# Token-norm statistics taken from the transposed rows in PSUM, with the row copy to SBUF ordered behind them

A Trainium2 kernel in raw Bass, reviewed for correctness before it was run.

## The reference

~~~python
import numpy as np
import jax
import jax.numpy as jnp
def _softmax(x, axis=-1):
    return jax.nn.softmax(x, axis=axis)
def _gelu(x):
    return jax.nn.gelu(x, approximate=True)
def _silu(x):
    return jax.nn.silu(x)
def _sigmoid(x):
    return jax.nn.sigmoid(x)
def _layernorm(x, axis=-1, eps=1e-05):
    m = jnp.mean(x, axis=axis, keepdims=True)
    v = jnp.var(x, axis=axis, keepdims=True)
    return (x - m) / jnp.sqrt(v + eps)
def _scatter_add(tgt, idx, src, axis=0):
    return tgt.at[idx].add(src)
def _segment_sum(src, seg, n):
    return jax.ops.segment_sum(src, seg, n)
kernel_name = 'mk_metaformer_d1_conv_nhwc512_r4_15d77f'
def setup_inputs(seed: int=0):
    np.random.seed(seed)
    _w = jnp.asarray
    def _rec_inputs():
        import jax
        import jax.numpy as jnp
        _gk = jax.random.key(seed)
        x = -0.000125 + 0.9999 * jax.random.normal(jax.random.fold_in(_gk, 1), (16, 16, 16, 128), jnp.float32)
        return x
    x = _rec_inputs()
    def _L0_conv_setup():
        import jax, jax.numpy as jnp
        import numpy as np
        GROUPS = 8
        STRIDES = (1, 1)
        DILATION = (1, 1)
        key = jax.random.key(seed)
        k1, k2, k3 = jax.random.split(key, 3)
        inputs = jax.random.normal(k1, (16, 16, 16, 128), dtype=jnp.float32)
        kernel = jax.random.normal(k2, (3, 3, 128 // GROUPS, 128), dtype=jnp.float32) * 0.05
        bias = jax.random.normal(k3, (128,), dtype=jnp.float32) * 0.05
        return {'inputs': inputs, 'kernel': kernel, 'bias': bias}
    _L0_conv_all = _L0_conv_setup()
    _L0_conv_in = {k: v for k, v in _L0_conv_all.items() if k in ('kernel', 'bias')}
    del _L0_conv_all
    def _L0_ffn_setup():
        import jax, jax.numpy as jnp
        import numpy as np
        B, S, D, H, E, K = (2, 512, 128, 256, 8, 2)
        def _moe(x, router_w, w_gate, w_up, w_down):
            bsz, seq, d = x.shape
            flat = x.reshape(-1, d)
            logits = flat @ router_w.T
            topk_vals, topk_idx = jax.lax.top_k(logits, K)
            topk_w = jax.nn.softmax(topk_vals, axis=-1)
            s = flat.shape[0]
            dense_w = jnp.zeros((s, E), dtype=flat.dtype).at[jnp.arange(s)[:, None], topk_idx].add(topk_w)
            g = jnp.einsum('sd,edh->esh', flat, w_gate)
            u = jnp.einsum('sd,edh->esh', flat, w_up)
            y = jnp.einsum('esh,ehd->esd', jax.nn.silu(g) * u, w_down)
            out = jnp.einsum('esd,se->sd', y, dense_w)
            return out.reshape(bsz, seq, d)
        key = jax.random.key(seed)
        k1, k2, k3, k4, k5 = jax.random.split(key, 5)
        return {'x': jax.random.normal(k1, (B, S, D), dtype=jnp.float32), 'router_w': jax.random.normal(k2, (E, D), dtype=jnp.float32) * D ** (-0.5), 'w_gate': jax.random.normal(k3, (E, D, H), dtype=jnp.float32) * D ** (-0.5), 'w_up': jax.random.normal(k4, (E, D, H), dtype=jnp.float32) * D ** (-0.5), 'w_down': jax.random.normal(k5, (E, H, D), dtype=jnp.float32) * H ** (-0.5)}
    _L0_ffn_all = _L0_ffn_setup()
    _L0_ffn_in = {k: v for k, v in _L0_ffn_all.items() if k in ('router_w', 'w_gate', 'w_up', 'w_down')}
    del _L0_ffn_all
    return {'x': x, 'L0_conv_kernel': _L0_conv_in['kernel'], 'L0_conv_bias': _L0_conv_in['bias'], 'L0_ffn_router_w': _L0_ffn_in['router_w'], 'L0_ffn_w_gate': _L0_ffn_in['w_gate'], 'L0_ffn_w_up': _L0_ffn_in['w_up'], 'L0_ffn_w_down': _L0_ffn_in['w_down']}
def reference(x, L0_conv_kernel, L0_conv_bias, L0_ffn_router_w, L0_ffn_w_gate, L0_ffn_w_up, L0_ffn_w_down):
    import jax
    import jax.numpy as jnp
    def _L0_conv_ref(inputs, kernel, bias):
        import jax, jax.numpy as jnp
        import numpy as np
        GROUPS = 8
        STRIDES = (1, 1)
        DILATION = (1, 1)
        out = jax.lax.conv_general_dilated(inputs, kernel, window_strides=STRIDES, padding='SAME', rhs_dilation=DILATION, dimension_numbers=('NHWC', 'HWIO', 'NHWC'), feature_group_count=GROUPS)
        out = out + bias
        return jax.nn.relu(out)
    def _L0_ffn_ref(x, router_w, w_gate, w_up, w_down):
        import jax, jax.numpy as jnp
        import numpy as np
        B, S, D, H, E, K = (2, 512, 128, 256, 8, 2)
        def _moe(x, router_w, w_gate, w_up, w_down):
            bsz, seq, d = x.shape
            flat = x.reshape(-1, d)
            logits = flat @ router_w.T
            topk_vals, topk_idx = jax.lax.top_k(logits, K)
            topk_w = jax.nn.softmax(topk_vals, axis=-1)
            s = flat.shape[0]
            dense_w = jnp.zeros((s, E), dtype=flat.dtype).at[jnp.arange(s)[:, None], topk_idx].add(topk_w)
            g = jnp.einsum('sd,edh->esh', flat, w_gate)
            u = jnp.einsum('sd,edh->esh', flat, w_up)
            y = jnp.einsum('esh,ehd->esd', jax.nn.silu(g) * u, w_down)
            out = jnp.einsum('esd,se->sd', y, dense_w)
            return out.reshape(bsz, seq, d)
        return _moe(x, router_w, w_gate, w_up, w_down)
    def _gn(v, G=32, eps=1e-05):
        B_, H_, W_, C_ = v.shape
        g = v.reshape(B_, H_, W_, G, C_ // G)
        m = jnp.mean(g, axis=(1, 2, 4), keepdims=True)
        s = jnp.var(g, axis=(1, 2, 4), keepdims=True)
        return ((g - m) / jnp.sqrt(s + eps)).reshape(v.shape)
    def _ln_c(v, eps=1e-06):
        m = jnp.mean(v, axis=-1, keepdims=True)
        s = jnp.var(v, axis=-1, keepdims=True)
        return (v - m) / jnp.sqrt(s + eps)
    def _ln_t(v, eps=1e-05):
        m = jnp.mean(v, axis=-1, keepdims=True)
        s = jnp.var(v, axis=-1, keepdims=True)
        return (v - m) / jnp.sqrt(s + eps)
    def _to_tokens(v):
        B_, H_, W_, C_ = v.shape
        return v.reshape(B_, H_ * W_, C_)
    def _from_tokens(t, like):
        return t.reshape(like.shape)
    x = x + _L0_conv_ref(_ln_c(x), L0_conv_kernel, L0_conv_bias)
    t = _to_tokens(x)
    t = t + _L0_ffn_ref(_ln_t(t), L0_ffn_router_w, L0_ffn_w_gate, L0_ffn_w_up, L0_ffn_w_down)
    x = _from_tokens(t, x)
    return x
_drawn_inputs = setup_inputs
def setup_inputs(seed=0):
    import zlib
    import numpy as np
    out = dict(_drawn_inputs(seed))
    spreads = {}
    factors = {}
    for name, (base, spread) in spreads.items():
        noise = np.random.default_rng([zlib.crc32(name.encode()), seed]).standard_normal(out[name].shape)
        drawn = base * np.exp(spread * noise) if base else spread * noise
        out[name] = jnp.asarray(drawn.astype(out[name].dtype))
    for name, factor in factors.items():
        out[name] = (out[name] * factor).astype(out[name].dtype)
    return out
~~~

## The kernel before

This version passed the check below.

Parts that the change does not touch are left out, as marked.

~~~python
from contextlib import ExitStack
import numpy as np
import concourse.bass as bass
from concourse import mybir
ALU = mybir.AluOpType
ACT = mybir.ActivationFunctionType
AX = mybir.AxisListType
F32 = mybir.dt.float32
F32R = mybir.dt.float32r
BF16 = mybir.dt.bfloat16
U32 = mybir.dt.uint32
I32 = mybir.dt.int32
P = 128
IMG, HH, WW = 2, 16, 16
PAIRS = HH // 2
N = IMG * HH * WW
TT = N // P
CHUNKS = 8
TOK = CHUNKS * N
E = 8
H = 256
GROUPS = 8
GC = P // GROUPS
CH = 2
HC = P // CH
HG = GROUPS // CH
BANDS = 2 * 3
EPS_CONV, EPS_FFN = 1e-6, 1e-5
BATCHES = [(n, n + 1) for n in range(CHUNKS)]
LAST = len(BATCHES) - 1
EARLY = 4
BATCH_OF = [b for b, (c0, c1) in enumerate(BATCHES) for _ in range(c0, c1)]
BT = TT
CAP = TOK + P
NULL = E * CAP
EARLY_TOK = BATCHES[EARLY][1] * N
T1 = -(-(EARLY_TOK - (E - 1) * (P - 1)) // P)
TILES = (TOK + (E - 1) * (P - 1)) // P
TA = TILES - T1
TILES += (T1 + TA + TILES) % 2
U1, U2, U3 = T1 // 2, (T1 + TA) // 2, (T1 + TA + TILES) // 2
UNITS = U3
TABLE_UNIT = U1 - 3
X_GROUPS = [(0, 1), (1, 2), (2, 4), (4, 6), (6, 8)]
META = P
RSTD, WA, WB, SLOT_A, SLOT_B, TOKEN = (META + i for i in range(6))
ROW_A = META + 6
ACC = ROW_A
ROW_B = ROW_A + P
WROW = 2 * 2 * H + 2 * P
RING = 8
NOWHERE = 1 << 20
ROUND = 12582912.0
def metaformer_moe(nc, x_rows, x_pairs, conv_k, conv_b, router, gate_up_w, down_w, out):
    zsa = nc.dram_tensor("zsa", [NULL + P, ROW_A], F32, kind="Internal").ap()
    zsb = nc.dram_tensor("zsb", [NULL + P, ROW_B], F32, kind="Internal").ap()
    with ExitStack() as ctx:
        def sb(name, shape, dt=F32):
            return ctx.enter_context(nc.sbuf_tensor(name, shape, dt))
        def sem(name):
            return ctx.enter_context(nc.semaphore(name))
# ... lines 62 to 82 left out
        pad = [sb(f"pad{b}", [P, CH * IMG, PAIRS + 1, WW + 2]) for b in range(2)]
        zr = sb("zr", [P, CHUNKS * TT, ROW_A])
        bn1, bn2 = sb("bn1", [P, CHUNKS * TT, 3]), sb("bn2", [P, CHUNKS * TT, 3])
        ve1, ve2 = sb("ve1", [P, CHUNKS * TT]), sb("ve2", [P, CHUNKS * TT])
# ... lines 87 to 119 left out
        def bank(name, cols=N):
            return ctx.enter_context(nc.psum_tensor(name, [P, cols], F32))
# ... lines 122 to 125 left out
        ps_conv = [ps_gu0[:, 0:N // CH], ps_gu0[:, N:N + N // CH]]
        ps_t = [ps_gu1[:, 0:N], ps_gu1[:, N:2 * N]]
        ps_gu = [ps_gu0[:], ps_gu1[:]]
        ps_y = [ps_y0[:], ps_y1[:]]
        ps_rw = ps_gu0[:, 0:CH * E]
        ps_table = ps_z[:, 2 * P:N]
        ps_c = [ps_t[0], ps_t[1], ps_h[:], ps_y1[:]] * 2
        ps_route = [(ps_h[:], ps_y1[:])[(b - LAST - 1) % 2] for b in range(len(BATCHES))]
        def logits_of(b):
# ... lines 135 to 158 left out
        xb_ready, conv_ready, t_ready = sem("xb_ready"), sem("conv_ready"), sem("t_ready")
        t_rows_ready, logits_ready, t_copied = sem("t_rows_ready"), sem("logits_ready"), sem("t_copied")
        bn2_ready, ve2_ready, rh_ready, rstd_written = (
            sem("bn2_ready"), sem("ve2_ready"), sem("rh_ready"), sem("rstd_written"))
        top_made, gap_made, ids_found, cab_ready, mask_ready, rank_ready = (
            sem("top_made"), sem("gap_made"), sem("ids_found"), sem("cab_ready"), sem("mask_ready"), sem("rank_ready"))
# ... lines 165 to 263 left out
        def _(pe):
# ... lines 265 to 303 left out
            def rows_and_logits(n):
                b = BATCH_OF[n]
                pe.wait_ge(t_ready, CH * n + 2)
                if n >= 2:
                    pe.wait_ge(t_copied, n - 1)
                else:
                    pe.wait_ge(w_lo_ready, n + 5)
                rows = ps_t[n % 2].rearrange("p (b k h c) -> p b k h c", b=IMG, k=2, h=CH)
                for i in range(IMG):
                    for h in range(CH):
                        last = nc.tensor.transpose(rows[:, i, :, h, :], xp[:, n, h, i * P:(i + 1) * P], ident[:])
                last.then_inc(t_rows_ready, 1)
                if n == 0:
                    pe.wait_ge(rwp_ready, 2)
# ... lines 318 to 403 left out
            centre(2)
            pe.wait_ge(ck_loaded[0], 16)
            pe.wait_ge(rwp_ready, 2)
            for n in range(CHUNKS):
                conv(n, 0)
                if n + 1 < CHUNKS:
                    transpose_x(n + 1)
                if n >= 2:
                    if n == 2:
                        pe.wait_ge(upper_ready, 1)
                        pe.wait_ge(consts_ready, 1)
                    rank(n - 2)
                if n >= 1:
                    rows_and_logits(n - 1)
                if n == 0:
                    centre(3)
                    pe.wait_ge(ck_loaded[1], 16)
                if n < CHUNKS - 1:
                    conv(n, 1)
                else:
                    conv(n, 1, range(0, 2))
                    table(0, entry1, 2, T1)
                    conv(n, 1, range(2, BANDS))
                if n == 0:
                    for e in range(4, E):
                        centre(e)
            keep_warm(ps_y0, 2)
            rows_and_logits(CHUNKS - 1)
            rank(LAST - 1)
            pe.wait_ge(w_lo_ready, E)
            pe.wait_ge(down_loaded, 16)
            pe.wait_ge(table_ready, 1)
            transpose_z(0)
            keep_warm(ps_y0, 2)
            at = {0: [expert_of(0, 0), expert_of(0, 1)]}
            for u in range(UNITS + 2):
                if u < UNITS:
                    if u == 0:
                        pe.wait_ge(t_ready, CH * CHUNKS)
                    if u == 1:
                        pe.wait_ge(t_copied, CHUNKS)
                    gate_up(u, 0, at[u])
                if u == 2:
                    rank(LAST)
                if u == UNITS - 1:
                    gate_up(u, 1, at[u])
                if u >= 2:
                    if u == 3:
                        pe.wait_ge(slots_ready, LAST + 1)
                    down(u - 2, at[u - 2])
                if u + 1 < UNITS:
                    if u == TABLE_UNIT + 1:
                        pe.wait_ge(table_ready, 2)
                    transpose_z(u + 1)
                if 1 <= u <= UNITS:
                    if u == 1:
                        pe.wait_ge(slots_ready, LAST)
                    transpose_h(u - 1)
                if u < UNITS - 1:
                    at[u + 1] = gate_up(u, 1, at[u])
                if u == TABLE_UNIT:
                    pe.wait_ge(z_hi_ready, u + 2)
                    pe.wait_ge(z_lo_ready, u + 2)
                    table(1, entry2, 5, TILES)
        @block.scalar
        def _(act):
            def normalise_x(n):
                group = [i for i, (c0, c1) in enumerate(X_GROUPS) if c0 <= n < c1][0]
                act.wait_ge(rstd1_ready, group + 1)
                if n >= 2:
                    act.wait_ge(xnT_ready, n - 1)
                out4 = xn[n % 2][:].rearrange("p (h b) (k c) -> p h b k c", h=CH, k=2)
                for t in range(TT):
                    i = n * TT + t
                    last = nc.scalar.activation(out4[:, :, t // 2, t % 2, :],
                                                xt[:, i, :].rearrange("p (h c) -> p h c", h=CH),
                                                ACT.Identity, bias=nmr1[:, i:i + 1], scale=rstd1[:, i:i + 1])
                last.then_inc(xn_ready, 1)
            def pads(n, which, done):
                rows, par = parities[which]
                nc.scalar.copy(pad[n % 2][rows, :, par:par + PAIRS, 1:1 + WW],
                               ps_x[n % 2][rows, :].rearrange(banded, q=CH * IMG, j=PAIRS)).then_inc(done, 1)
            def pad_both(n):
                act.wait_ge(xnT_ready, n + 1)
                if n >= 2:
                    act.wait_ge(conv_ready, CH * (n - 1))
                pads(n, 0, pad_even)
                if n >= 1:
                    pads(n, 1, pad_odd)
            def add_bias(n):
                act.wait_ge(xp_loaded[n], 16)
                for h in range(CH):
                    last = nc.scalar.activation(xp[:, n, h], xp[:, n, h], ACT.Identity, bias=bias[:, h:h + 1])
                last.then_inc(xb_ready, 1)
            def copy_rows(n):
                act.wait_ge(t_rows_ready, n + 1)
                nc.scalar.copy(zr[:, n * TT:(n + 1) * TT, 0:P], ps_t[n % 2].rearrange("p (t c) -> p t c", c=P)
                               ).then_inc(t_copied, 1)
            def weigh(b):
                c0, c1 = BATCHES[b]
                act.wait_ge(gap_ready, b + 1)
                if b >= 1:
                    act.wait_ge(w_ready, b)
                nc.scalar.activation(th[:], gap_n[:], ACT.Tanh).then_inc(th_ready, 1)
                act.wait_ge(rh_ready, b + 1)
                nc.scalar.activation(zr[:, c0 * TT:c1 * TT, RSTD], rh[:, c0 * TT:c1 * TT], ACT.Copy, scale=2.0
                                     ).then_inc(rstd_written, 1)
            def weight_heads(e):
                act.wait_ge(centred, e + 1)
                nc.scalar.copy(wall3[:, e, 0:2 * H], ps_c[e]).then_inc(w_hi_ready, 1)
            def router_blocks():
                act.wait_ge(rwc_ready, 1)
                act.wait_ge(rwp_zeroed, 1)
                for k, (rows, _) in enumerate(parities):
                    nc.scalar.copy(rwp[rows, :, k, :], ps_rw[rows, :].rearrange("p (h e) -> p h e", h=CH)
                                   ).then_inc(rwp_ready, 1)
            def z_heads(u):
                act.wait_ge(zT_ready, u + 1)
                if u >= 2:
                    act.wait_ge(gu_ready, 2 * u - 2)
                nc.scalar.copy(z_hi[u % 2][:].rearrange("p s c -> p (s c)"), ps_z[:, 0:2 * P]).then_inc(z_hi_ready, 1)
            def silu(u, s):
                act.wait_ge(gu_ready, 2 * u + s + 1)
                if u >= 2 and s == 0:
                    act.wait_ge(h_ready, u - 1)
                nc.scalar.activation(sg[u % 2][:, s, :], ps_gu[u % 2][:, s * N:s * N + H], ACT.Silu,
                                     scale=zt[:, u % RING, s, RSTD:RSTD + 1]).then_inc(sg_ready, 1)
            def h_cols(u):
                act.wait_ge(hps_ready, u + 1)
                if u >= 2:
                    act.wait_ge(yps_ready, u - 1)
                nc.scalar.copy(hT[u % 2][:].rearrange("p s c -> p (s c)"), ps_h[:]).then_inc(hT_ready, 1)
            act.dma_start(bias[:], conv_b).then_inc(bias_loaded, 16)
            act.dma_start(rwt[:], router).then_inc(rw_loaded, 16)
            act.wait_ge(neghalf_ready, 1)
            nc.scalar.activation(th[:], neghalf[:, 0:BT], ACT.Silu)
            normalise_x(0)
            router_blocks()
            act.wait_ge(pads_zeroed, 2)
            pad_both(0)
            weight_heads(0)
            weight_heads(1)
            normalise_x(1)
            weight_heads(2)
            act.wait_ge(bias_loaded, 16)
            add_bias(0)
            for n in range(CHUNKS):
                if n >= 2:
                    weigh(n - 2)
                if n + 1 < CHUNKS:
                    pad_both(n + 1)
                if n == 0:
                    weight_heads(3)
                if n >= 1:
                    copy_rows(n - 1)
                if n + 2 < CHUNKS:
                    normalise_x(n + 2)
                if n + 1 < CHUNKS:
                    add_bias(n + 1)
                if n == 0:
                    for e in range(4, E):
                        weight_heads(e)
            weigh(LAST - 1)
            copy_rows(CHUNKS - 1)
            z_heads(0)
            for u in range(UNITS + 2):
                if u < UNITS:
                    silu(u, 0)
                if u + 1 < UNITS:
                    z_heads(u + 1)
                if 1 <= u <= UNITS:
                    h_cols(u - 1)
                if u < UNITS:
                    silu(u, 1)
                if u == 1:
                    weigh(LAST)
        @block.vector
        def _(dve):
            def stats_x(n):
                dve.wait_ge(x_loaded[n], 16)
                for t in range(0, TT, 2):
                    i = n * TT + t
                    last = nc.vector.bn_stats(bn1[:, i:i + 2, :].rearrange("p t k -> p (t k)"),
                                              xt[:, i:i + 2, :].rearrange("p t c -> p c t"))
                last.then_inc(bn1_ready, 1)
            def variance_x(group):
                c0, c1 = X_GROUPS[group]
                i = slice(c0 * TT, c1 * TT)
                dve.wait_ge(bn1_ready, c1)
                nc.vector.tensor_scalar(ve1[:, i], bn1[:, i, 2], 1.0 / P, EPS_CONV, ALU.mult, ALU.add
                                        ).then_inc(ve1_ready, 1)
            def shift_x(group):
                c0, c1 = X_GROUPS[group]
                i = slice(c0 * TT, c1 * TT)
                dve.wait_ge(rstd1_made, group + 1)
                nc.vector.scalar_tensor_tensor(nmr1[:, i], bn1[:, i, 1], -1.0, rstd1[:, i], ALU.mult, ALU.mult
                                               ).then_inc(rstd1_ready, 1)
            def pad_odd_of_first():
                rows, par = parities[1]
                dve.wait_ge(xnT_ready, 1)
                nc.vector.tensor_copy(pad[0][rows, :, par:par + PAIRS, 1:1 + WW],
                                      ps_x[0][rows, :].rearrange(banded, q=CH * IMG, j=PAIRS)).then_inc(pad_odd, 1)
            def weight_tails(e):
                dve.wait_ge(w_hi_ready, e + 1)
                nc.vector.tensor_tensor(wall3[:, e, 2 * H:4 * H], ps_c[e], wall3[:, e, 0:2 * H].bitcast(F32),
                                        ALU.subtract).then_inc(w_lo_ready, 1)
            def residual(n, h):
                dve.wait_ge(conv_ready, CH * n + h + 1)
                if h == 0:
                    dve.wait_ge(xb_ready, n + 1)
                nc.vector.scalar_tensor_tensor(xp[:, n, h], ps_conv[h], negbias[:, h:h + 1], xp[:, n, h],
                                               ALU.max, ALU.add).then_inc(t_ready, 1)
            def stats_t(n):
                dve.wait_ge(t_copied, n + 1)
                for t in range(0, TT, 2):
                    i = n * TT + t
                    last = nc.vector.bn_stats(bn2[:, i:i + 2, :].rearrange("p t k -> p (t k)"),
                                              zr[:, i:i + 2, 0:P].rearrange("p t c -> p c t"))
                last.then_inc(bn2_ready, 1)
            def variance_t(b):
                c0, c1 = BATCHES[b]
                i = slice(c0 * TT, c1 * TT)
                dve.wait_ge(bn2_ready, c1)
                nc.vector.tensor_scalar(ve2[:, i], bn2[:, i, 2], 4.0 / P, 4.0 * EPS_FFN, ALU.mult, ALU.add
                                        ).then_inc(ve2_ready, 1)
            def top_two(b):
                c = (BATCHES[b][1] - BATCHES[b][0]) * TT
                logits = logits_of(b)
                dve.wait_ge(logits_ready, BATCHES[b][1])
                for t in range(c):
                    last = nc.vector.max(top[:, t, :], logits[:, t, :])
                last.then_inc(top_made, 1)
                dve.wait_ge(top_made, b + 1)
                for t in range(c):
                    last = nc.vector.max_index(top_id[:, t, :], top[:, t, :], logits[:, t, :])
                last.then_inc(ids_found, 1)
                nc.vector.tensor_tensor(gap[:, 0:c], top[:, 0:c, 0], top[:, 0:c, 1], ALU.subtract).then_inc(gap_made, 1)
            def order_pair(b):
                c = (BATCHES[b][1] - BATCHES[b][0]) * TT
                dve.wait_ge(ids_found, b + 1)
                nc.vector.tensor_tensor(cab[:, 0:c, 0], top_id[:, 0:c, 0], top_id[:, 0:c, 1], ALU.min)
                nc.vector.tensor_tensor(cab[:, 0:c, 1], top_id[:, 0:c, 0], top_id[:, 0:c, 1], ALU.max
                                        ).then_inc(cab_ready, 1)
                nc.vector.tensor_tensor(sign[:, 0:c], top_id[:, 0:c, 0], top_id[:, 0:c, 1], ALU.is_lt
                                        ).then_inc(gap_step, 1)
                dve.wait_ge(cab_ready, b + 1)
                if b >= 1:
                    dve.wait_ge(rank_ready, b)
                nc.vector.tensor_tensor(
                    mask[:, BT - c:BT, :].rearrange("p t (k e) -> p t k e", k=2),
                    iod[:, 0:c].rearrange("p t (o e) -> p t o e", o=1).broadcast_to([P, c, 2, E]),
                    cab[:, 0:c].rearrange("p t (k o) -> p t k o", o=1).broadcast_to([P, c, 2, E]), ALU.is_equal
                ).then_inc(mask_ready, 1)
            def scale_gap(b):
                c0, c1 = BATCHES[b]
                c = (c1 - c0) * TT
                dve.wait_ge(gap_made, b + 1)
                dve.wait_ge(gap_step, 2 * b + 1)
                nc.vector.scalar_tensor_tensor(gap2[:, 0:c], sign[:, 0:c], 0.5, gap[:, 0:c], ALU.subtract, ALU.mult
                                               ).then_inc(gap_step, 1)
                dve.wait_ge(gap_step, 2 * b + 2)
                dve.wait_ge(rh_ready, b + 1)
                if b >= 1:
                    dve.wait_ge(th_ready, b)
                nc.vector.scalar_tensor_tensor(gap_n[:, 0:c], gap2[:, 0:c], 2.0, rh[:, c0 * TT:c1 * TT],
                                               ALU.mult, ALU.mult).then_inc(gap_ready, 1)
            def slots(b):
                c0, c1 = BATCHES[b]
                c = (c1 - c0) * TT
                ranks = ranks_of(b)
                start = ecap[:].rearrange("p k e -> p (k e)") if b == 0 else base[:, b - 1, :]
                if b >= 1:
                    dve.wait_ge(base_ready, b)
                dve.wait_ge(rank_ready, b + 1)
                nc.vector.tensor_tensor(place[:, 0:c], ranks[:, 0:c, :],
                                        start.rearrange("p (o e) -> p o e", o=1).broadcast_to([P, c, 2 * E]), ALU.add
                                        ).then_inc(slot_step, 1)
                nc.vector.tensor_tensor(base[:, b, :], ranks[:, c, :], start, ALU.add).then_inc(base_ready, 1)
                if b == LAST:
                    dve.wait_ge(base_ready, LAST + 1)
                    nc.vector.tensor_copy(base_i[:], base[0:1, LAST, :]).then_inc(regions_ready, 1)
                dve.wait_ge(slot_step, 3 * b + 1)
                nc.vector.tensor_tensor(chosen[:, 0:c], mask[:, BT - c:BT, :], place[:, 0:c], ALU.mult
                                        ).then_inc(slot_step, 1)
                dve.wait_ge(slot_step, 3 * b + 2)
                nc.vector.tensor_reduce(slot_f[:, 0:c], chosen[:, 0:c].rearrange("p t (k e) -> p t k e", k=2),
                                        AX.X, ALU.add).then_inc(slot_step, 1)
                dve.wait_ge(slot_step, 3 * b + 3)
                nc.vector.tensor_copy(zr[:, c0 * TT:c1 * TT, SLOT_A:SLOT_B + 1].bitcast(U32), slot_f[:, 0:c]
                                      ).then_inc(slots_ready, 1)
            def write_weights(b):
                c0, c1 = BATCHES[b]
                i = slice(c0 * TT, c1 * TT)
                c = (c1 - c0) * TT
                dve.wait_ge(th_ready, b + 1)
                nc.vector.scalar_tensor_tensor(zr[:, i, WA], th[:, 0:c], 1.0, rh[:, i], ALU.add, ALU.mult)
                nc.vector.scalar_tensor_tensor(zr[:, i, WB], th[:, 0:c], 1.0, rh[:, i], ALU.subtract, ALU.mult,
                                               reverse0=True).then_inc(w_ready, 1)
            def rounding_constants():
                nc.vector.tensor_scalar(floor_c[:], ecap[:, 0, :], 1.0 / P, 127.0 / 256, ALU.mult, ALU.add)
                nc.vector.tensor_scalar(ceil_c[:], ecap[:], 1.0 / P, -127.0 / 256, ALU.mult, ALU.add
                                        ).then_inc(rounding_ready, 1)
            def early_table():
                dve.wait_ge(base_ready, EARLY + 1)
                dve.wait_ge(rounding_ready, 1)
                nc.vector.scalar_tensor_tensor(fl_a[:], base[:, EARLY, 0:E], 1.0 / P, floor_c[:], ALU.mult, ALU.subtract
                                               ).then_inc(table1_step, 2)
                dve.wait_ge(table1_step, 2)
                nc.vector.tensor_scalar(fl[:], fl_a[:], ROUND, ROUND, ALU.add, ALU.subtract).then_inc(table1_step, 1)
                dve.wait_ge(table1_step, 3)
                nc.vector.tensor_tensor(tri1[:], tri[:],
                                        fl[:].rearrange("p (o e) -> p o e", o=1).broadcast_to([P, E, E]), ALU.mult
                                        ).then_inc(table1_step, 1)
# ... lines 717 to 829 left out
            dve.wait_ge(upper_made, 2)
            nc.vector.tensor_copy(upper[:], upper_f[:]).then_inc(upper_ready, 1)
            shift_x(1)
            dve.wait_ge(pads_zeroed, 2)
            pad_odd_of_first()
            weight_tails(0)
            weight_tails(1)
            stats_x(2)
            weight_tails(2)
            stats_x(3)
            variance_x(2)
            dve.wait_ge(negbias_ready, 1)
            dve.wait_ge(consts_ready, 1)
            dve.wait_ge(iod_ready, 5)
            rounding_constants()
            for n in range(CHUNKS):
                if n == 1:
                    residual(0, 1)
                if n == 2:
                    shift_x(3)
                if n == 3:
                    shift_x(4)
                if 1 <= n <= 2:
                    stats_x(2 * n + 2)
                    stats_x(2 * n + 3)
                    variance_x(n + 2)
                residual(n, 0)
                if n == 0:
                    shift_x(2)
                    for e in range(3, E):
                        weight_tails(e)
                if n >= 2:
                    slots(n - 2)
                    write_weights(n - 2)
                if n == CHUNKS - 1:
                    early_row()
                if n >= 1:
                    stats_t(n - 1)
                    variance_t(n - 1)
                    top_two(n - 1)
                    residual(n, 1)
                    order_pair(n - 1)
                    scale_gap(n - 1)
                if n == CHUNKS - 2:
                    early_table()
            slots(LAST - 1)
            z_tails(0)
            write_weights(LAST - 1)
            stats_t(CHUNKS - 1)
            variance_t(LAST)
            z_tails(1)
            gated(0)
            top_two(LAST)
            order_pair(LAST)
            z_tails(2)
            scale_gap(LAST)
            early_used()
            gated(1)
            slots(LAST)
            write_weights(LAST)
            for u in range(2, UNITS + 2):
                if u == TABLE_UNIT + 1:
                    full_row()
                if u != TABLE_UNIT:
                    add_rows(u - 2)
                if u + 1 < UNITS:
                    z_tails(u + 1)
                if u == TABLE_UNIT:
                    add_rows(u - 2)
                if u < UNITS:
                    gated(u)
                if u == 2:
                    full_counts()
                if u == 3:
                    full_table()
        @block.gpsimd
        def _(pool):
            last_row = nc.gpsimd.to_reg(NULL - 1)
            last_token = nc.gpsimd.to_reg(TOK - 1)
            def rstd_x(group):
                c0, c1 = X_GROUPS[group]
                i = slice(c0 * TT, c1 * TT)
                pool.wait_ge(ve1_ready, group + 1)
                nc.gpsimd.tensor_tensor(rstd1[:, i], ve1[:, i], neghalf[:, 0:(c1 - c0) * TT], ALU.pow
                                        ).then_inc(rstd1_made, 1)
            def half_rstd_t(b):
                c0, c1 = BATCHES[b]
                i = slice(c0 * TT, c1 * TT)
                pool.wait_ge(ve2_ready, b + 1)
                nc.gpsimd.tensor_tensor(rh[:, i], ve2[:, i], neghalf[:, 0:(c1 - c0) * TT], ALU.pow
                                        ).then_inc(rh_ready, 1)
            def dispatch(n, first, last):
                if first == 0:
                    pool.wait_ge(w_ready, n + 1)
                    pool.wait_ge(rstd_written, n + 1)
                for i in range(n * TT + first, n * TT + last):
                    nc.gpsimd.indirect_dma_start(
                        zsa, bass.IndirectOffsetOnAxis(zr[:, i, SLOT_A:SLOT_A + 1].bitcast(U32), 0),
                        zr[:, i, :], None, bounds_check=last_row, oob_is_err=False
                    ).then_inc(scattered[n], 16)
            def pass_on(u):
                pool.wait_ge(y_ready, u + 1)
                for s in range(2):
                    row = zt[:, u % RING, s]
                    nc.gpsimd.indirect_dma_start(
                        zsb, bass.IndirectOffsetOnAxis(row[:, SLOT_B:SLOT_B + 1].bitcast(U32), 0),
                        row, None, bounds_check=last_row, oob_is_err=False
                    ).then_inc(stored[u % RING], 16)
            def report_landed(u):
                pool.wait_ge(stored[u % RING], through_ring(u))
                nc.gpsimd.sem_inc(landed, 2)
            def put_out(u):
                pool.wait_ge(y_ready, u + 1)
                for s in range(2):
                    row = zt[:, u % RING, s]
                    nc.gpsimd.indirect_dma_start(
                        out, bass.IndirectOffsetOnAxis(row[:, TOKEN:TOKEN + 1].bitcast(U32), 0),
                        row[:, ACC:ACC + P], None, bounds_check=last_token, oob_is_err=False
                    ).then_inc(stored[u % RING], 16)
            nc.gpsimd.memset(ident[:], 0.0).then_inc(ident_zeroed, 1)
            nc.gpsimd.memset(neghalf[:], -0.5).then_inc(neghalf_ready, 1)
            pool.wait_ge(ident_zeroed, 1)
            nc.gpsimd.affine_select(out=ident[:], in_=ident[:], compare_op=ALU.not_equal, fill=1.0, base=0,
                                    pattern=[[-1, P]], channel_multiplier=1).then_inc(ident_ready, 1)
            nc.gpsimd.memset(cmat[:], -1.0 / P).then_inc(cmat_zeroed, 1)
            pool.wait_ge(cmat_zeroed, 1)
            nc.gpsimd.affine_select(out=cmat[:], in_=cmat[:], compare_op=ALU.not_equal, fill=1.0 - 1.0 / P, base=0,
                                    pattern=[[-1, P]], channel_multiplier=1).then_inc(cmat_ready, 1)
            pool.wait_ge(neghalf_ready, 1)
            nc.gpsimd.memset(warm[:], 4.0).then_inc(neghalf_ready, 1)
            pool.wait_ge(neghalf_ready, 2)
            nc.gpsimd.tensor_tensor(warm[:], warm[:], neghalf[:], ALU.pow)
            rstd_x(0)
            nc.gpsimd.memset(upper_f[:], 1.0).then_inc(upper_made, 1)
            nc.gpsimd.memset(tri[:], 1.0).then_inc(tri_made, 1)
            pool.wait_ge(upper_made, 1)
            nc.gpsimd.affine_select(out=upper_f[:], in_=upper_f[:], compare_op=ALU.is_gt, fill=0.0, base=0,
                                    pattern=[[1, P]], channel_multiplier=-1).then_inc(upper_made, 1)
            rstd_x(1)
            pool.wait_ge(tri_made, 1)
            nc.gpsimd.affine_select(out=tri[:], in_=tri[:], compare_op=ALU.is_ge, fill=0.0, base=0,
                                    pattern=[[1, E], [-1, E]], channel_multiplier=0).then_inc(iod_ready, 1)
            nc.gpsimd.iota(iod[:], pattern=[[0, BT], [1, E]], base=0, channel_multiplier=0,
                           allow_small_or_imprecise_dtypes=True).then_inc(iod_ready, 1)
            nc.gpsimd.iota(ecap[:], pattern=[[0, 2], [CAP, E]], base=0, channel_multiplier=0,
                           allow_small_or_imprecise_dtypes=True).then_inc(iod_ready, 1)
            nc.gpsimd.iota(tile_id[:], pattern=[[0, 1]], base=0, channel_multiplier=1,
                           allow_small_or_imprecise_dtypes=True).then_inc(iod_ready, 1)
            nc.gpsimd.iota(tile_row[:], pattern=[[0, 1]], base=0, channel_multiplier=P,
                           allow_small_or_imprecise_dtypes=True).then_inc(iod_ready, 1)
            rstd_x(2)
            nc.gpsimd.iota(zr[:, :, TOKEN].bitcast(I32), pattern=[[P, CHUNKS * TT]], base=0, channel_multiplier=1
                           ).then_inc(ids_ready, 1)
            nc.gpsimd.memset(nulls[:], 0.0).then_inc(nulls_zeroed, 1)
            pool.wait_ge(nulls_zeroed, 1)
            nc.gpsimd.memset(nulls[:, SLOT_A:TOKEN + 1].bitcast(U32), NOWHERE).then_inc(nulls_ready, 1)
            pool.wait_ge(ids_ready, 1)
            rstd_x(3)
            half_rstd_t(0)
            rstd_x(4)
            for n in range(CHUNKS - 1):
                dispatch(n, 0, TT // 2)
                half_rstd_t(n + 1)
                dispatch(n, TT // 2, TT)
            dispatch(CHUNKS - 1, 0, TT)
            for u in range(U2):
                if 2 <= u < U2 - 1:
                    report_landed(u - 2)
                if u >= U2 - 2:
                    report_landed(u - 1)
                pass_on(u)
            report_landed(U2 - 1)
            for u in range(U2, U3):
                put_out(u)
def kernel(x, L0_conv_kernel, L0_conv_bias, L0_ffn_router_w, L0_ffn_w_gate, L0_ffn_w_up, L0_ffn_w_down):
    import concourse.bacc as bacc
    from concourse.bass_utils import run_bass_kernel_spmd
    gate, up, down = (np.asarray(w) for w in (L0_ffn_w_gate, L0_ffn_w_up, L0_ffn_w_down))
    x = np.asarray(x)
    tokens = x.reshape(CHUNKS, IMG, PAIRS, 2, WW, P).transpose(0, 1, 3, 2, 4, 5).reshape(CHUNKS, TT, P, P)
    pairs = x.reshape(CHUNKS, IMG, PAIRS, 2, WW, CH, HC).transpose(0, 3, 6, 5, 1, 2, 4)
    taps = np.pad(np.asarray(L0_conv_kernel).reshape(3, 3, GC, CH, HG, GC), [(1, 1)] + [(0, 0)] * 5)
    bands = np.stack([np.stack([np.stack([taps[2 * below + 2 - odd_in - odd_out] for odd_out in range(2)])
                                for below in range(2)]) for odd_in in range(2)])
    bands = bands.transpose(0, 6, 4, 5, 1, 3, 2, 7)
    blocks = np.zeros(bands.shape[:-1] + (HG, GC), bands.dtype)
    for g in range(HG):
        blocks[:, g, ..., g, :] = bands[:, g]
    arrays = {
        "x_rows": tokens.transpose(0, 2, 1, 3),
        "x_pairs": pairs.reshape(CHUNKS, P, N),
        "conv_k": blocks.reshape(P, CH * BANDS, P),
        "conv_b": np.tile(np.asarray(L0_conv_bias).reshape(CH, HC).T, (2, 1)),
# ... lines 1023 to 1028 left out
    args = [nc.dram_tensor(k, a.shape, mybir.dt.from_np(a.dtype), kind="ExternalInput").ap()
            for k, a in arrays.items()]
    out = nc.dram_tensor("out", [TOK, P], F32, kind="ExternalOutput").ap()
# ... lines 1032 to 1035 left out
~~~

## The change

The second layer norm's `bn_stats` now reads the transposed tokens in `ps_t` as soon as TensorE has written them, so VectorE no longer waits for ScalarE's copy into `zr`. ScalarE's `copy_rows` then waits for the statistics, so the two engines do not read one PSUM bank together. The scatter on GpSimd gains its own wait on `t_copied`, since the statistics no longer imply that the rows are in `zr`.

~~~diff
--- before.py
+++ after.py
@@ -495,9 +495,9 @@
                 for h in range(CH):
                     last = nc.scalar.activation(xp[:, n, h], xp[:, n, h], ACT.Identity, bias=bias[:, h:h + 1])
                 last.then_inc(xb_ready, 1)
             def copy_rows(n):
-                act.wait_ge(t_rows_ready, n + 1)
+                act.wait_ge(bn2_ready, n + 1)
                 nc.scalar.copy(zr[:, n * TT:(n + 1) * TT, 0:P], ps_t[n % 2].rearrange("p (t c) -> p t c", c=P)
                                ).then_inc(t_copied, 1)
             def weigh(b):
                 c0, c1 = BATCHES[b]
@@ -613,13 +613,13 @@
                     dve.wait_ge(xb_ready, n + 1)
                 nc.vector.scalar_tensor_tensor(xp[:, n, h], ps_conv[h], negbias[:, h:h + 1], xp[:, n, h],
                                                ALU.max, ALU.add).then_inc(t_ready, 1)
             def stats_t(n):
-                dve.wait_ge(t_copied, n + 1)
+                dve.wait_ge(t_rows_ready, n + 1)
                 for t in range(0, TT, 2):
                     i = n * TT + t
                     last = nc.vector.bn_stats(bn2[:, i:i + 2, :].rearrange("p t k -> p (t k)"),
-                                              zr[:, i:i + 2, 0:P].rearrange("p t c -> p c t"))
+                                              ps_t[n % 2][:, t * P:(t + 2) * P].rearrange("p (t c) -> p c t", t=2))
                 last.then_inc(bn2_ready, 1)
             def variance_t(b):
                 c0, c1 = BATCHES[b]
                 i = slice(c0 * TT, c1 * TT)
@@ -921,8 +921,9 @@
             def dispatch(n, first, last):
                 if first == 0:
                     pool.wait_ge(w_ready, n + 1)
                     pool.wait_ge(rstd_written, n + 1)
+                    pool.wait_ge(t_copied, n + 1)
                 for i in range(n * TT + first, n * TT + last):
                     nc.gpsimd.indirect_dma_start(
                         zsa, bass.IndirectOffsetOnAxis(zr[:, i, SLOT_A:SLOT_A + 1].bitcast(U32), 0),
                         zr[:, i, :], None, bounds_check=last_row, oob_is_err=False
~~~

## The check

The check is the build for the chip, then a run in the instruction-level simulator with its race detector on. The run must end, and the outputs must be finite and agree with the reference within bounds. The ways it can end:

A. it passes
B. a data race: two accesses to the same memory (SBUF, PSUM or DRAM) that nothing orders, a PSUM bank conflict among them
C. a semaphore race: a wait that different increments can meet, or an increment or clear that is not ordered with a wait and can change what the wait sees
D. deadlock or hang: instructions wait on each other for ever, whether the build finds the cycle, the simulator stops, or the run times out
E. NaN or inf turns up in an output or on the way
F. wrong values: finite, but they differ from the reference by more than the check allows
G. a read of memory that was never written or still holds another tile's data, or an access out of bounds
H. the build refuses the kernel: no space, an operand or instruction that the hardware rules do not allow, or a check of the builder such as low-precision accumulation
I. the chip stops the program with an error

## The review, before the run

The change reverses one edge. Before, ScalarE copied chunk n and VectorE's `stats_t(n)` followed. Now `copy_rows(n)` waits with `act.wait_ge(bn2_ready, n + 1)`, so ScalarE follows VectorE. The main risk is a cycle with the program order of the two queues, so both must be walked to the end.

**Main loop, trips 1 to 7.** ScalarE trip n runs `weigh(n-2)`, `pad_both(n+1)`, `copy_rows(n-1)`. VectorE trip n runs `residual(n, 0)`, `slots(n-2)`, `write_weights(n-2)`, then `stats_t(n-1)`.
- `write_weights(n-2)` needs `th_ready` from `weigh(n-2)`, which ScalarE issues before `copy_rows(n-1)`.
- `residual(n, 0)` needs `conv(n, 0)`, fed by pads that ScalarE made in trip n-1, and `add_bias(n)`, also from trip n-1.
- `rows_and_logits(n-1)` needs `t_ready` from VectorE trip n-1 (for chunk 0 from `residual(0, 1)`, at the start of trip 1) and, from chunk 2 on, an older `t_copied`.

No cycle arises here, so chunks 0 to 6 go through.

**Tail.** The order of the calls after the loop is unchanged.
- ScalarE: `weigh(LAST - 1)`, `copy_rows(CHUNKS - 1)`, `z_heads(0)`.
- VectorE: `slots(LAST - 1)`, `z_tails(0)`, `write_weights(LAST - 1)`, `stats_t(CHUNKS - 1)`.

`copy_rows(7)` needs `bn2_ready` at 8. After the loop it stands at 7, and the eighth increment is `stats_t(7)`. VectorE must pass `z_tails(0)` first.

The body of `z_tails` is left out. It forms the low part of the split whose high part is `z_hi`, as `weight_tails` does after `w_hi_ready`. So it must wait for `z_hi_ready` at 1. Only `z_heads(0)` gives that first increment, and it sits behind `copy_rows(7)` in ScalarE's in-order queue.

The circle is: ScalarE at `copy_rows(7)` waits for `stats_t(7)`; `stats_t(7)` sits behind `z_tails(0)`; `z_tails(0)` waits for `z_heads(0)`; `z_heads(0)` sits behind `copy_rows(7)`. TensorE cannot break it, because `t_rows_ready` reaching 8 no longer releases ScalarE. GpSimd also stops, at `dispatch(6)`, since `write_weights(6)` lies behind `z_tails(0)`. Before the change, `copy_rows(7)` needed only `t_rows_ready` at 8, so `z_heads(0)` could run.

**PSUM `ps_t`.** TensorE writes it; VectorE and then ScalarE read it.
- Write to first read is ordered by `dve.wait_ge(t_rows_ready, n + 1)`, and to ScalarE's read through `bn2_ready`.
- The next write of the bank waits with `pe.wait_ge(t_copied, n - 1)`, which follows both reads of chunk n-2.
- `gate_up(1)` reuses these banks behind `pe.wait_ge(t_copied, CHUNKS)`.
- Each half is 512 fp32, one 2 KiB bank per the Trainium skill's PSUM page, so VectorE and ScalarE working on different chunks use different banks. On one chunk the new wait serialises them.

**`zr` columns 0 to 127.** ScalarE writes them and the scatter reads them. `pool.wait_ge(t_copied, n + 1)` orders the first half of each dispatch, and queue order covers the second half. That wait adds no loop-time cycle, because `w_ready` n+1 already comes after `weigh(n)`, which follows `copy_rows(n)` for chunks 0 to 6.

**Counts.** `bn2_ready`, `t_rows_ready` and `t_copied` each gain one per chunk, and every changed wait asks for n + 1. The counts match; the order of the queues does not.

**Shapes and numerics.** `ps_t[n % 2][:, t * P:(t + 2) * P].rearrange("p (t c) -> p c t", t=2)` gives [128, 128, 2], interleaving two tokens as the `zr` view did. The fp32 values are the same. VectorE may read PSUM, and there is one tensor input. The old version's scale and epsilon are untouched.

**Least trust.** The tail pair `copy_rows(CHUNKS - 1)` before `z_heads(0)`, against `z_tails(0)` before `stats_t(CHUNKS - 1)`.

A 3%, B 1%, C 0.5%, D 94%, E 0.3%, F 0.3%, G 0.3%, H 0.5%, I 0.1%

Forecast: D

## The result

The version deadlocked.

~~~text
DeadlockException: Deadlock detected!
simulate(): machine quiescent with 23 timeline(s) still parked — deadlock:
  core 0 I-206: parked on SemWait { wait: SyncWait { sync_type: semaphore, id: 196, ant_name: Some("regions_ready"), wait_mode: sem_ge_imm, wait_value: Some(1), wait_reg: None }, receive_overhead_ns: 0 }
  core 0 I-4414: parked on SemWait { wait: SyncWait { sync_type: semaphore, id: 165, ant_name: Some("bn2_ready"), wait_mode: sem_ge_imm, wait_value: Some(8), wait_reg: None }, receive_overhead_ns: 8 }
  core 0 I-4416: parked on DeviceAcquire { device: Engine { engine: Activation, component: WAIT_STAGE }, role: OTHER, parts: DeviceParts { mask: 65535, mode: 0 } }
  core 0 I-4418: parked on DeviceAcquire { device: Engine { engine: Activation, component: WAIT_STAGE }, role: OTHER, parts: DeviceParts { mask: 65535, mode: 0 } }
  core 0 I-4420: parked on DeviceAcquire { device: Engine { engine: Activation, component: WAIT_STAGE }, role: OTHER, parts: DeviceParts { mask: 65535, mode: 0 } }
  core 0 I-4422: parked on DeviceAcquire { device: Engine { engine: Activation, component: WAIT_STAGE }, role: OTHER, parts: DeviceParts { mask: 65535, mode: 0 } }
  core 0 I-4424: parked on DeviceAcquire { device: Engine { engine: Activation, component: WAIT_STAGE }, role: OTHER, parts: DeviceParts { mask: 65535, mode: 0 } }
  core 0 I-4426: parked on DeviceAcquire { device: Engine { engine: Activation, component: WAIT_STAGE }, role: OTHER, parts: DeviceParts { mask: 65535, mode: 0 } }
  core 0 I-5273: parked on SemWait { wait: SyncWait { sync_type: semaphore, id: 209, ant_name: Some("z_hi_ready"), wait_mode: sem_ge_imm, wait_value: Some(1), wait_reg: None }, receive_overhead_ns: 7 }
  core 0 I-5275: parked on DeviceAcquire { device: Engine { engine: DVE, component: WAIT_STAGE }, role: OTHER, parts: DeviceParts { mask: 65535, mode: 0 } }
  core 0 I-5276: parked on DeviceAcquire { device: Engine { engine: DVE, component: WAIT_STAGE }, role: OTHER, parts: DeviceParts { mask: 65535, mode: 0 } }
  core 0 I-5278: parked on DeviceAcquire { device: Engine { engine: DVE, component: WAIT_STAGE }, role: OTHER, parts: DeviceParts { mask: 65535, mode: 0 } }
  core 0 I-5279: parked on DeviceAcquire { device: Engine { engine: DVE, component: WAIT_STAGE }, role: OTHER, parts: DeviceParts { mask: 65535, mode: 0 } }
  core 0 I-5281: parked on DeviceAcquire { device: Engine { engine: DVE, component: WAIT_STAGE }, role: OTHER, parts: DeviceParts { mask: 65535, mode: 0 } }
[cut]
~~~

## The repair

A later version passed the same check. Against the failing version:

~~~diff
--- before.py
+++ after.py
@@ -866,23 +866,23 @@
                 if n >= 1:
                     stats_t(n - 1)
                     variance_t(n - 1)
                     top_two(n - 1)
                     residual(n, 1)
                     order_pair(n - 1)
                     scale_gap(n - 1)
                 if n == CHUNKS - 2:
                     early_table()
+            stats_t(CHUNKS - 1)
+            variance_t(LAST)
             slots(LAST - 1)
             z_tails(0)
             write_weights(LAST - 1)
-            stats_t(CHUNKS - 1)
-            variance_t(LAST)
             z_tails(1)
             gated(0)
             top_two(LAST)
             order_pair(LAST)
             z_tails(2)
             scale_gap(LAST)
             early_used()
             gated(1)
             slots(LAST)
~~~

## Which parts matter

Each of these was run through the same check:

- only the part of the repair at lines 875 to 875 (from `slots(LAST - 1)`) of the failing version: failed with a data race ("RaceCondition: Single-core race (core 0) / READ(bn2) without proper synchronization with prior op WRITE(bn2) which is DVE instruction #256, but this READ is only synchronized with DVE instructions through #251. / Prior Instruction I-5283 : DVE BNStats wait:S[t_rows_ready]>=8 out=[dt.float32@bn2_set+84:[[96, 128], [1, 6]]] in=[dt.float32@ps_gu1_set+512:[[1024, 128], [1, 128], [128, 2]]] ")
- only the part of the repair at lines 878 to 879 (from `stats_t(CHUNKS - 1)`) of the failing version: deadlocked, as before

## Why

**The fault.** The edge that closes the circle is in `copy_rows`: `act.wait_ge(bn2_ready, n + 1)`. It makes ScalarE wait for a VectorE step that, for the last chunk only, stands behind work needing a later ScalarE step. For chunk 7 the wait asks for 8, because `stats_t` gives `bn2_ready` one increment per chunk.

The code order in the two queues after the loops is:
- ScalarE: `weigh(LAST - 1)`, `copy_rows(CHUNKS - 1)`, `z_heads(0)`.
- VectorE: `slots(LAST - 1)`, `z_tails(0)`, `write_weights(LAST - 1)`, `stats_t(CHUNKS - 1)`.

VectorE's loop calls `stats_t(n - 1)` for n from 1 to 7, so `bn2_ready` stands at 7 when both loops end. ScalarE stops at `copy_rows(7)`, which wants 8. The eighth increment comes from `stats_t(7)`, behind `z_tails(0)` on VectorE. `z_tails(0)` wants `z_hi_ready` at 1. The increment that would meet it comes from `z_heads(0)`, which is behind `copy_rows(7)` on ScalarE. Neither queue can move.

The message shows both ends. I-4414 is parked on `bn2_ready` with wait value 8, and the instructions after it are parked on the Activation wait stage. I-5273 is parked on `z_hi_ready` with wait value 1, and those after it on the DVE wait stage. The wait on `regions_ready` is downstream: that semaphore is raised in `slots(LAST)`, later on VectorE than `z_tails(0)`.

Before the change, `copy_rows(7)` needed only `t_rows_ready` at 8, which TensorE gives, so `z_heads(0)` could follow.

**The repair.** It moves `stats_t(CHUNKS - 1)` and `variance_t(LAST)` ahead of `slots(LAST - 1)` and `z_tails(0)`. `stats_t(7)` waits only for `t_rows_ready` at 8, so `bn2_ready` can reach 8 before VectorE needs `z_heads(0)`. ScalarE then runs `copy_rows(7)` and `z_heads(0)`, and `z_tails(0)` is released. This cures the cause: the circle no longer exists.

Both halves of the move are needed, as the runs of parts show.
- Removing the late calls alone leaves no `stats_t(7)` at all. `bn2_ready` stays at 7 and the version deadlocks as before.
- Adding the early calls alone ended in a race report instead of the deadlock, and the code then calls `stats_t(7)` twice. The second `variance_t(LAST)` waits for `bn2_ready` at 8, a value the first copy already supplied, so nothing orders its read of `bn2` after the second write.

The race message fits the second copy. Offset 84 in `bn2` is 28 × 3, the first token tile of chunk 7. The last VectorE result waited for before it is the `tensor_reduce` in `slots(LAST - 1)`. Counting on from there gives `tensor_copy`, `z_tails(0)`, two instructions of `write_weights` and then the first `bn_stats`. That is five steps, from #251 to #256, if `z_tails(0)` is one instruction; its body is left out.

The changed read in `stats_t` and the new `t_copied` wait in `dispatch` are not links of the circle, and the repair leaves them as they are.

**Not settled.** The runs do not show whether the two calls had to precede `slots(LAST - 1)` or only `z_tails(0)`. Placing them just before `z_tails(0)` was not run. Moving `z_heads(0)` ahead of `copy_rows(CHUNKS - 1)` on ScalarE was not run either. The listing is cut and does not name the engine of I-206, so the parked points of TensorE and GpSimd cannot be read from it.

## On a chip

A chip would hang too: the circle lies in the program order of two queues and the semaphore values, not in timing. The Trainium skill's TensorE page calls the ScalarE and VectorE queues strict FIFO, and its page on debugging hangs lists unsatisfiable semaphore waits as a cause of hangs. The kernel was not run on a chip.

## The review in hindsight

The review was right in letter and in cause. The deciding step was to leave the steady loop and write out both tails: "`copy_rows(7)` needs `bn2_ready` at 8. After the loop it stands at 7". It then placed `z_tails(0)` before `stats_t(7)` on one queue and `z_heads(0)` after `copy_rows(7)` on the other.

The body of `z_tails` was not printed. The review inferred its wait on `z_hi_ready` at 1 from the pattern of `weight_tails`, and the tool's message shows exactly that wait. Its remark that the counts match while the order of the queues does not is the fault in short. Its statement that GpSimd stops at `dispatch(6)` follows from the code, but the cut listing does not show it.

## What to carry to other kernels

When a change reverses which of two engines goes first, the matching increments and waits are not enough: walk both queues in code order, and walk the tail after the loop separately, because calls there are often interleaved with the next phase. Here seven chunks had no cycle and only the eighth closed one. When moving a producer earlier, remove the old call as well: a second copy behind a threshold already met leaves its reader unordered, which the run with only the early calls reported as a race.
